# A change to a kernel

A Trainium2 kernel in raw Bass. Each change is traced through the code before it is run; then its result is given, and at the end why.

## The inputs

From the reference program:

~~~python
kernel_name = 'mk_gnn_ffn_d1_gnn_r32_94fe14'
~~~

The reference program's inputs, by name, type and shape:

~~~text
x: float32 [625, 512]
src: int32 [20000]
dst: int32 [20000]
L0_gnn_W: float32 [512, 512]
L0_gnn_b_w: float32 [512]
L0_gnn_a: float32 [1024]
L0_gnn_b_a: float32 []
L0_ffn_Wr: float32 [512, 8]
L0_ffn_br: float32 [8]
L0_ffn_W1: float32 [8, 512, 512]
L0_ffn_b1: float32 [8, 512]
L0_ffn_W2: float32 [8, 512, 512]
L0_ffn_b2: float32 [8, 512]
~~~

## The kernel

This version passes the check below. Parts that the changes do not touch are left out, as marked.

~~~python
from contextlib import ExitStack
import concourse.bass as bass
from concourse import mybir
F32 = mybir.dt.float32
BF16 = mybir.dt.bfloat16
F32R = mybir.dt.float32r
I32 = mybir.dt.int32
U32 = mybir.dt.uint32
ALU = mybir.AluOpType
ACT = mybir.ActivationFunctionType
AX_X = mybir.AxisListType.X
N = 625
D = 512
E = 20000
NE = 8
NB = 5
BP = N // NB
KB = D // 128
EPS = 1e-5
SLOPE = 0.2
MAX_W = 3e38
MIN_DEN = 1e-38
CH = 125
NCH = E // CH
EP = NCH // 2
# ... lines 26 to 29 left out
GN = 100
NG = -(-N // GN)
NP = NG * GN
# ... lines 33 to 49 stand in the diff
OHW = SW + WC
CAP = 128
ROUNDS = -(-N // CAP)
ROW = D + 5
GATE, TOK, MEAN, VAR, RSTD = D, D + 1, D + 2, D + 3, D + 4
HALF = D // 2
BASE_L, SD, SS_HIGH, SS_LOW, LOGIT, ONE = 0, NE, NE + 1, NE + 2, NE + 3, 2 * NE + 3
H0 = ONE + 1
HW0 = H0 + HALF
HXW = HW0 + HALF
AGG0 = NE + 1
NCAT = 3 + NE
# ... lines 62 to 71 left out
def gnn_ffn(nc, x, src, dst, w_gnn, b_w, a, b_a, w_r, b_r, w1, b1, w2, b2, out):
    ctx = ExitStack()
    with ctx:
        offset = {}
        def sb(name, shape, dt=F32):
            offset[name] = -(-nc.sbuf_base // 32) * 32
            return ctx.enter_context(nc.sbuf_tensor(name, shape, dt))
        def over(host, skip, name, shape):
            return nc.alloc_sbuf_tensor_at(name, shape, F32R, offset=offset[host] + 4 * skip)
        def sem(name):
            return ctx.enter_context(nc.semaphore(name))
        rows = sb("rows", [BP, NB, ROW])
        xn = sb("xn", [BP, NB, D])
        xnT = sb("xnT", [128, KB, N])
        hx = sb("hx", [BP, NB, HXW])
        wexp_xsT = sb("wexp_xsT", [128, NB * NP])
        wexp = wexp_xsT[0:BP, :].rearrange("p (k n) -> p k n", k=NB)
        wt_fill = sb("wt_fill", [128, NB * NP])
        fill = wt_fill[:, 0:ROW]
# ... lines 91 to 97 stand in the diff
        cat = sb("cat", [128, KB, NCAT])
        cat_b = sb("cat_b", [128, KB, 2 + NE])
        ba_bc = sb("ba_bc", [BP, 1])
        ba_part = sb("ba_part", [BP, 2])
        bias = wt_fill[0:BP, 2 * 1024 + 128:2 * 1024 + 128 + HXW]
        wxT = wt_fill[0:NCAT, 2 * 1024 + 128 + HXW:2 * 1024 + 128 + HXW + D]
# ... lines 104 to 106 left out
        b1T = sb("b1T", [128, NE * KB])
# ... lines 108 to 139 left out
        ones_f = sb("ones_f", [128, 128])
        ones_b = sb("ones_b", [128, 128], BF16)
        zeros_b = sb("zeros_b", [128, 512], BF16)
        ident = sb("ident", [128, 128])
# ... lines 144 to 147 left out
        stats = sb("stats", [BP, 2, 6])
        mv = sb("mv", [BP, NB, 2])
        rstd1 = sb("rstd1", [BP, NB])
        vare = sb("vare", [BP, 2, NB])
        std1 = sb("std1", [BP, NB])
        base_l = sb("base_l", [BP, NB, NE])
        minus_half = sb("minus_half", [BP, 1])
        shift1 = sb("shift1", [BP, 2, NB])
# ... lines 156 to 175 left out
        pairs = [ctx.enter_context(nc.psum_tensor(f"pair{i}", [128, 2, 512], F32)) for i in range(4)]
        pb = [pairs[i // 2][:, i % 2, :] for i in range(8)]
        turn_bank = [pb[6], pb[7]]
        key_bank = pb[5]
        cols_ps = pb[4][:, 0:3 * KB]
        wrT_ps = pb[3][:, 0:KB * NE]
        b1_ps = pb[0][:, 64:64 + NE * KB]
        wr_ps = pb[3][:, 64:64 + NE]
        const_ps = pb[4][0:BP, 16:16 + 2 + NE]
        wxT_ps = pb[5][0:NCAT, :]
# ... lines 186 to 195 stand in the diff
        over_sum = pb[3][0:1, 64:65]
        xsT_bank = [pb[2], pb[1]]
        near_bank = [pb[2], pb[5]]
        l1_bank = [(pb[3], pb[4]), (pb[5], pb[6])]
        l2_bank = [pb[7], pb[0]]
        x_loaded = [sem(f"x_loaded{b}") for b in range(NB)]
        x_tail_loaded = sem("x_tail_loaded")
# ... lines 203 to 206 left out
        wg_loaded = [sem(f"wg_loaded{k}") for k in range(2)]
# ... lines 208 to 210 left out
        ba_loaded = sem("ba_loaded")
# ... lines 212 to 222 left out
        keys_copied = sem("keys_copied")
        src_paired = sem("src_paired")
        key_d_made = sem("key_d_made")
# ... lines 226 to 231 stand in the diff
        xnT_ready = sem("xnT_ready")
        sdst_done = sem("sdst_done")
        diag_ready = sem("diag_ready")
# ... lines 235 to 238 left out
        b1_turned = sem("b1_turned")
        b1_copied = sem("b1_copied")
        wr_centred = sem("wr_centred")
        cols_turned = sem("cols_turned")
        cols_copied = sem("cols_copied")
        w_turned = sem("w_turned")
        w_turn_copied = sem("w_turn_copied")
        cat_made = sem("cat_made")
        cat_b_made = sem("cat_b_made")
        wx_done = sem("wx_done")
        wx_copied = sem("wx_copied")
# ... lines 250 to 253 left out
        sd_ready = sem("sd_ready")
        leaky_made = sem("leaky_made")
# ... lines 256 to 266 left out
        h_copied = sem("h_copied")
# ... lines 268 to 303 left out
        y_ready = sem("y_ready")
        out_written = sem("out_written")
        block = ctx.enter_context(nc.Block())
# ... lines 307 to 313 stand in the diff
        def _(sp):
            def load_x(b):
                sp.dma_start(rows[0:XW, b, 0:D], x[b * BP:b * BP + XW, :]).then_inc(x_loaded[b], 16)
            sp.dma_start(edge_i[:, 0, :, :], src.rearrange("(p h c) -> p h c", h=2, c=CH)).then_inc(edges_loaded, 16)
            sp.dma_start(rows[XW:BP, :, 0:D],
# ... lines 319 to 331 stand in the diff
                         fill[:, :].unsqueeze(1).to_broadcast([128, NE, ROW])).then_inc(fill_stored, 16)
            def load_weights(r, e):
                n = r * NE + e
                if not (isinstance(n, int) and n < WBUF):
                    sp.wait_ge(l2_done, n - WBUF + 1)
                sp.dma_start(w1_sb[:, e % WBUF, :, :],
                             w1[e].rearrange("(k p) f -> p k f", p=128)).then_inc(w_loaded[e], 16)
                sp.dma_start(w2_sb[:, e % WBUF, :, :],
                             w2[e].rearrange("(k p) f -> p k f", p=128)).then_inc(w_loaded[e], 16)
            def load_slots(r):
                sp.wait_ge(rows_scattered, (r + 1) * (16 * NB))
                for e in (2, 0, 3, 1, *range(4, NE)):
                    sp.dma_start(xs[:, e, :], xs_dram[e * CAP:(e + 1) * CAP, :]).then_inc(xs_loaded[e], 16)
            for e in range(WBUF):
                load_weights(0, e)
            sp.wait_ge(wt_done, NG)
            sp.dma_start(b2_bc, b2.partition_broadcast(128)).then_inc(b2_loaded, 16)
# ... lines 349 to 351 left out
            sp.wait_ge(over_flag, 1)
            more = sp.value_load(flags[0:1, 1:2])
            with sp.If(more != 0):
                with sp.Fori(1, ROUNDS) as r:
                    for e in range(WBUF):
                        load_weights(r, e)
                    sp.wait_ge(out_written, r * (16 * NE))
# ... lines 359 to 362 left out
        def _(pool):
            chain = [0]
            def link(ins):
                chain[0] += 1
                ins.then_inc(pool_chain, 1)
                pool.wait_ge(pool_chain, chain[0])
            nc.gpsimd.memset(ones_f[:, :], 1.0).then_inc(ones_made, 1)
# ... lines 370 to 374 left out
            nc.gpsimd.iota(shift[:, :], pattern=[[window_start(32) - window_start(0), NCH // 32], [156, 4], [39, 4], [20, 2]],
                           base=window_start(0), channel_multiplier=0,
                           allow_small_or_imprecise_dtypes=True).then_inc(consts_made, 1)
            link(nc.gpsimd.memset(minus_half[:, :], -0.5))
            for i, (at, q) in enumerate(SAME_WINDOW):
# ... lines 380 to 382 left out
            link(nc.gpsimd.memset(bias[:, 0:ONE], 0.0))
            nc.gpsimd.memset(bias[:, ONE:ONE + 1], 1.0).then_inc(bias_zeroed, 1)
            nc.gpsimd.memset(wg[:, :, ONE:ONE + 1], 0.0)
# ... lines 386 to 401 stand in the diff
            pool.wait_ge(wx_copied, 1)
# ... lines 403 to 408 stand in the diff
                                    std1[:, :].unsqueeze(2).to_broadcast([BP, NB, NE]), ALU.mult).then_inc(base_scaled, 1)
            nc.gpsimd.iota(rows[:, :, TOK:TOK + 1].bitcast(I32), pattern=[[BP, NB], [0, 1]], base=0, channel_multiplier=1)
            nc.gpsimd.iota(first_slot[:, :], pattern=[[CAP, NE]], base=-int(BASE), channel_multiplier=0,
                           allow_small_or_imprecise_dtypes=True)
            nc.gpsimd.iota(iota_g[:, :], pattern=[[1, GW]], base=0, channel_multiplier=0,
                           allow_small_or_imprecise_dtypes=True)
            link(nc.gpsimd.memset(lower[:, :], 1.0))
# ... lines 416 to 422 stand in the diff
                                        -1.0, ALU.mult, ALU.mult).then_inc(shift_ready, 1)
            slot_bound = pool.to_reg(NE * CAP - 1)
            token_bound = pool.to_reg(N - 1)
            def scatter_rows(r, b):
                pool.wait_ge(slots_ready, r * NB + b + 1)
                pool.sem_inc(pool_gate, 1)
                pool.indirect_dma_start(
                    out=xs_dram, out_offset=bass.IndirectOffsetOnAxis(ap=slot_i[:, b:b + 1].bitcast(U32), axis=0),
                    in_=rows[:, b, :], in_offset=None, bounds_check=slot_bound,
# ... lines 432 to 458 left out
        def _(act):
            act.dma_start(edge_i[:, 1, :, :], dst.rearrange("(p h c) -> p h c", h=2, c=CH)).then_inc(edges_loaded, 16)
            act.dma_start(wr_rows[:, :], w_r.rearrange("(k p) e -> k (p e)", p=128)).then_inc(wr_loaded, 16)
            act.dma_start(col_rows[0:2 * KB, :], a.rearrange("(k p) -> k p", p=128)).then_inc(cols_loaded, 16)
# ... lines 463 to 479 stand in the diff
                act.wait_ge(ba_parts_made, 1)
                for i in range(2):
                    nc.scalar.activation(bias[:, SS_HIGH + i:SS_HIGH + i + 1], const_ps[:, i:i + 1], ACT.Identity,
                                         bias=ba_part[:, i:i + 1])
                nc.scalar.copy(bias[:, LOGIT:LOGIT + NE], const_ps[:, 2:2 + NE]).then_inc(bias_made, 1)
# ... lines 485 to 515 stand in the diff
                    rel = key_d[0:CH, 1, :, 0].rearrange("p (g c) -> p g c", g=8)[:, at, :]
# ... lines 517 to 525 stand in the diff
            for k in range(NB):
                act.wait_ge(h_copied, copies(k, 0))
                nc.scalar.activation(diag[:, k, :], ident[0:BP, 0:BP], ACT.Copy,
                                     scale=hx[:, k, SD:SD + 1]).then_inc(diag_ready, 1)
            def exp_leaky(k):
                act.wait_ge(leaky_made, k + 1)
# ... lines 532 to 540 stand in the diff
                act.wait_ge(w_loaded[e], 32)
                if e < 2:
                    act.wait_ge(h_done, 2 * NB)
                else:
                    act.wait_ge(l2_done, e - 1)
                nc.scalar.copy(w2_hi[e % 2][:, :, :], w2_sb[:, e % WBUF, :, :]).then_inc(w2_hi_made, 1)
            high_w2(0)
            high_w2(1)
            def normalise_row(b):
                act.wait_ge(shift_ready, b + 1)
                nc.scalar.activation(xn[:, b, :], rows[:, b, 0:D], ACT.Identity, bias=shift1[:, 1, b:b + 1],
                                     scale=rows[:, b, RSTD:RSTD + 1]).then_inc(xn2_ready, 1)
            def gate(b):
                act.wait_ge(lmin_ready, b + 1)
                nc.scalar.activation(gate_e[:, b, :], lg[:, b, :], ACT.Exp, bias=lmin[:, b:b + 1], scale=-1.0,
                                     accum_out=gsum[:, b:b + 1]).then_inc(gates_exp, 1)
# ... lines 557 to 582 left out
            def relu(r, e):
# ... lines 584 to 586 left out
                for f in range(2):
                    last = nc.scalar.activation(h1T[:, e % 2, f, :], l1_bank[e % 2][0][:, f * CAP:(f + 1) * CAP], ACT.Relu,
                                                bias=b1T[:, e * KB + f:e * KB + f + 1])
# ... lines 590 to 600 left out
        def _(dve):
            chain = [0]
            def link(ins):
                chain[0] += 1
                ins.then_inc(dve_chain, 1)
                dve.wait_ge(dve_chain, chain[0])
            def make_keys():
                dve.wait_ge(edges_loaded, 2 * 16)
                link(nc.vector.tensor_copy(edge_f[:, :, :, :], edge_i[:, :, :, :]))
                srcf, dstf, hi = edge_f[:, 0, :, :], edge_f[:, 1, :, :], hi_f[:, :, :]
                link(nc.vector.tensor_scalar(hi, srcf, float(BP // 2), 1.0 / BP, ALU.subtract, ALU.mult))
                link(nc.vector.tensor_scalar(hi, hi, ROUND, ROUND, ALU.add, ALU.subtract))
                nc.vector.scalar_tensor_tensor(key_f[:, 0, :, :], hi, -float(BP), srcf, ALU.mult, ALU.add)
                nc.vector.scalar_tensor_tensor(key_f[:, 1, :, :], dstf, float(NB), hi, ALU.mult,
                                               ALU.add).then_inc(keys_made, 1)
# ... lines 616 to 622 stand in the diff
                nc.vector.tensor_copy(cat[:, :, 0], a_dst)
                nc.vector.tensor_scalar(cat[:, :, 1], a_src, 1.0 - SLOPE, None, ALU.mult)
                nc.vector.tensor_scalar(cat[:, :, 2], a_src, SLOPE, None, ALU.mult).then_inc(cat_made, 1)
                link(nc.vector.tensor_tensor(cat_b[:, :, 0], a_dst, a_src, ALU.add))
                dve.wait_ge(wr_summed, 1)
                dve.wait_ge(wr_copied, 1)
                nc.vector.scalar_tensor_tensor(cat[:, :, 3:NCAT], wr_ps.unsqueeze(1).to_broadcast([128, KB, NE]), 1.0 / D,
                                               wr_sb[:, :, :], ALU.mult, ALU.subtract).then_inc(wr_centred, 1)
                link(nc.vector.tensor_tensor(cat_b[:, :, 1], cat_b[:, :, 0], b_col, ALU.mult))
                nc.vector.tensor_scalar(cat_b[:, :, 0], cat_b[:, :, 1], 1.0 - SLOPE, None, ALU.mult)
                dve.wait_ge(wr_centred, 1)
                nc.vector.tensor_tensor(cat_b[:, :, 2:2 + NE], cat[:, :, 3:NCAT],
                                        b_col.unsqueeze(2).to_broadcast([128, KB, NE]), ALU.mult)
                link(nc.vector.tensor_copy(wg[:, :, BASE_L:BASE_L + NE], cat[:, :, 3:NCAT]))
                nc.vector.tensor_scalar(cat_b[:, :, 1], cat_b[:, :, 1], SLOPE, None, ALU.mult).then_inc(cat_b_made, 1)
            make_keys()
            dve.wait_ge(x_tail_loaded, 16)
# ... lines 640 to 648 left out
            def onehots(q):
# ... lines 650 to 652 left out
                to = ring[0:CH, (q % RB) * BAT:(q % RB) * BAT + n, :]
                first, width = WINDOWS[q]
                for s, c0, w, i0 in ((0, 0, SW, 0), (1, SW, width, first)):
                    shape = [CH, n, w // 2, 2]
                    ins = nc.vector.tensor_tensor(
                        to[:, :, c0:c0 + w].rearrange("p c (w t) -> p c w t", t=2),
                        iota_b[0:CH, i0:i0 + w].rearrange("p (w t) -> p w t", t=2).unsqueeze(1).to_broadcast(shape),
                        key_d[0:CH, s, q * BAT:q * BAT + n, :].unsqueeze(2).to_broadcast(shape), ALU.is_equal)
                ins.then_inc(onehots_made, 1)
            def weigh(g, ready, ps, done):
                at = bass.ds(g * GN, GN)
                dve.wait_ge(*ready)
                nc.vector.scalar_tensor_tensor(wt[:, :, at], wexp[:, :, at], MAX_W,
                                               ps[0:BP, 0:GW].rearrange("p (n k) -> p k n", k=NB),
                                               ALU.min, ALU.mult).then_inc(done, 1)
# ... lines 668 to 691 stand in the diff
                if q == SMALL_AFTER:
                    dve.wait_ge(bad_summed, 1)
                    nc.vector.tensor_copy(flags[0:1, 0:1], bad_sum).then_inc(bad_flag, 1)
                for k in LEAKY_AT.get(q, ()):
                    leaky(k)
                for g in WEIGH.get(q, ()):
# ... lines 698 to 706 left out
            with dve.If(outside != 0):
# ... lines 708 to 711 left out
                with dve.Fori(0, NG) as g:
                    with dve.Fori(0, NCH) as c:
                        dve.wait_ge(gen_used, g * NCH + c + 1)
# ... lines 715 to 718 left out
                    nc.vector.tensor_scalar(keyT[0:CH, 1, :], keyT[0:CH, 1, :], -float(GW), None, ALU.add).then_inc(gen_wt, 1)
# ... lines 720 to 724 left out
            def add_gnn(b):
                pair, rden = agg_pair[b % 2], den[:, b % 2, 1:2]
                if b < NB - 1:
# ... lines 728 to 730 left out
                    nc.vector.scalar_tensor_tensor(halves, pair[0:BP, :, AGG0:AGG0 + HALF], rden, halves, ALU.mult,
                                                   ALU.add).then_inc(x2_ready, 1)
# ... lines 733 to 735 left out
                else:
                    dve.wait_ge(agg_half, 1)
                    invert_den(b)
                    for t in range(2):
# ... lines 740 to 742 left out
                        ins = nc.vector.scalar_tensor_tensor(half, pair[0:BP, t, AGG0:AGG0 + HALF], rden, half, ALU.mult, ALU.add)
# ... lines 744 to 750 left out
                nc.vector.tensor_scalar(vare[:, 1, b:b + 1], rows[:, b, VAR:VAR + 1], EPS, None, ALU.add).then_inc(var_ready, 1)
                nc.vector.scalar_tensor_tensor(raw[:, b, :], pair[0:BP, 0, 0:NE], rden, base_l[:, b, :], ALU.mult,
                                               ALU.add).then_inc(raw_ready, 1)
            def choose(b):
                dve.wait_ge(raw_ready, b + 1)
                dve.wait_ge(rstd_ready, NB + b + 1)
# ... lines 757 to 769 left out
            def find_slot(b):
# ... lines 771 to 774 left out
                link(nc.vector.tensor_tensor_reduce(out=prod[:, b, :], in0=rank_bank[0:BP, b * NE:(b + 1) * NE],
                                                    in1=hot[:, b, :], scale=1.0, scalar=BASE, op0=ALU.mult, op1=ALU.add,
                                                    accum_out=rank[:, b:b + 1]))
                link(nc.vector.tensor_scalar(over[:, b:b + 1], rank[:, b:b + 1], BASE + CAP, FAR, ALU.is_ge, ALU.mult))
                nc.vector.scalar_tensor_tensor(slot_i[:, b:b + 1], rank[:, b:b + 1], emin[:, b:b + 1], over[:, b:b + 1],
                                               ALU.add, ALU.add).then_inc(slots_ready, 1)
                nc.vector.scalar_tensor_tensor(slot_f[:, b:b + 1], rank[:, b:b + 1], emin[:, b:b + 1], over[:, b:b + 1],
                                               ALU.add, ALU.add).then_inc(slot_f_ready, 1)
# ... lines 783 to 797 left out
            nc.vector.tensor_reduce(novr[:, :], over[:, :], AX_X, ALU.add).then_inc(over_made, 1)
            dve.wait_ge(over_summed, 1)
            nc.vector.tensor_copy(flags[0:1, 1:2], over_sum).then_inc(over_flag, 1)
            def round_dve(r, step):
# ... lines 802 to 807 left out
                def scale_x(e):
# ... lines 809 to 811 left out
                    nc.vector.tensor_scalar(xs_n[:, e % 2, :], xs[:, e, 0:D], xs[:, e, MEAN:MEAN + 1],
                                            xs[:, e, RSTD:RSTD + 1], ALU.subtract, ALU.mult).then_inc(xs_n_ready, 1)
                def add_b2(e):
                    dve.wait_ge(xs_loaded[e], r * 16 + 16)
                    dve.wait_ge(xs_n_ready, n(e))
                    nc.vector.scalar_tensor_tensor(xs[:, e, 0:D], b2_bc[:, e, :], xs[:, e, GATE:GATE + 1],
                                                   xs[:, e, 0:D], ALU.mult, ALU.add).then_inc(step, 1)
# ... lines 819 to 834 left out
                def finish(e):
                    dve.wait_ge(l2_done, n(e))
                    dve.wait_ge(step, n(e))
                    nc.vector.scalar_tensor_tensor(xs[:, e, 0:D], l2_bank[e % 2][:, :], xs[:, e, GATE:GATE + 1],
                                                   xs[:, e, 0:D], ALU.mult, ALU.add).then_inc(y_ready, 1)
# ... lines 840 to 862 left out
            dve.wait_ge(b1_copied, 1)
# ... lines 864 to 866 left out
            with dve.If(more != 0):
                with dve.Fori(1, ROUNDS) as r:
                    dve.wait_ge(rows_scattered, r * (16 * NB))
                    nc.vector.tensor_scalar(rank[:, :], rank[:, :], -float(CAP), None, ALU.add).then_inc(round_chain, 1)
                    dve.wait_ge(round_chain, r * 4 - 3)
                    nc.vector.tensor_scalar(over[:, :], rank[:, :], BASE + CAP, FAR, ALU.is_ge, ALU.mult).then_inc(round_chain, 1)
                    nc.vector.scalar_tensor_tensor(under[:, :], rank[:, :], BASE, emin[:, :], ALU.is_lt,
                                                   ALU.mult).then_inc(round_chain, 1)
                    dve.wait_ge(round_chain, r * 4 - 1)
                    nc.vector.scalar_tensor_tensor(over[:, :], under[:, :], -FAR, over[:, :], ALU.mult,
                                                   ALU.add).then_inc(round_chain, 1)
                    dve.wait_ge(round_chain, r * 4)
                    nc.vector.tensor_tensor(over[:, :], over[:, :], emin[:, :], ALU.add).then_inc(slot_chain, 1)
                    dve.wait_ge(slot_chain, r)
                    nc.vector.tensor_tensor(slot_i[:, :], over[:, :], rank[:, :], ALU.add).then_inc(slots_ready, NB)
                    round_dve(r, b2_added)
        @block.tensor
        def _(pe):
            def keep_busy(n, bank):
                for _ in range(n):
                    nc.tensor.matmul(bank[:, 0:128], ones_f[:, :], ones_f[:, :], start=True, stop=True,
                                     skip_group_check=True)
# ... lines 889 to 891 left out
            def turn_keys():
                pe.wait_ge(keys_made, 1)
                for s in range(2):
                    for h in range(2):
                        at = s * NCH + h * EP
                        last = nc.tensor.transpose(key_bank[0:CH, at:at + EP], key_f[:, s, h, :], ident[0:EP, 0:EP])
                last.then_inc(keys_turned, 1)
            def turn_x(b):
                pe.wait_ge(xn_ready, b + 1)
                if b >= 2:
                    pe.wait_ge(xnT_ready, b - 1)
                for k in range(KB):
                    last = nc.tensor.transpose(turn_bank[b % 2][:, k * BP:(k + 1) * BP], xn[:, b, k * 128:(k + 1) * 128],
                                               ident[0:BP, 0:BP])
                last.then_inc(xn_turned, 1)
            def turn_columns():
                pe.wait_ge(cols_loaded, 2 * 16)
                nc.tensor.transpose(cols_ps, col_rows[:, :], ident[0:3 * KB, 0:3 * KB]).then_inc(cols_turned, 1)
            def turn_wr():
                pe.wait_ge(wr_loaded, 16)
                for e in range(NE):
                    last = nc.tensor.transpose(wrT_ps[:, e * KB:(e + 1) * KB],
                                               wr_rows[:, :].rearrange("k (p e) -> k e p", e=NE)[:, e, :], ident[0:KB, 0:KB])
                last.then_inc(wr_turned, 1)
            def sum_wr():
                pe.wait_ge(wr_copied, 1)
                for k in range(KB):
                    last = nc.tensor.matmul(wr_ps, ones_f[:, :], wr_sb[:, k, :], start=(k == 0), stop=(k == KB - 1),
                                            skip_group_check=True)
                last.then_inc(wr_summed, 1)
            def turn_b1():
                pe.wait_ge(b1_loaded, 16)
# ... lines 924 to 936 stand in the diff
                pe.wait_ge(cat_made, 1)
                pe.wait_ge(wr_centred, 1)
                pe.wait_ge(keys_copied, 1)
                for j in range(KB):
                    last = nc.tensor.matmul(wxT_ps, cat[:, j, :], w_turn[:, j, :], start=(j == 0), stop=(j == KB - 1))
                last.then_inc(wxT_done, 1)
            def turn_wx():
                pe.wait_ge(wxT_copied, 1)
                pe.wait_ge(bias_made, 1)
                for k in range(KB):
                    last = nc.tensor.transpose(wx_ps[:, k * NCAT:(k + 1) * NCAT], wxT[:, k * 128:(k + 1) * 128],
                                               ident[0:NCAT, 0:NCAT])
                last.then_inc(wx_done, 1)
            def sum_consts():
                pe.wait_ge(cat_b_made, 1)
                pe.wait_ge(w_turn_copied, KB - 1)
                for j in range(KB):
                    last = nc.tensor.matmul(const_ps, ones_f[:, 0:BP], cat_b[:, j, :], start=(j == 0),
                                            stop=(j == KB - 1), skip_group_check=True)
                last.then_inc(consts_summed, 1)
            def project(i):
                b, t = HALVES[i]
                at = slice(HW0, HXW) if t else slice(0, HW0)
# ... lines 960 to 971 stand in the diff
                                            wg[:, k, at], start=(k == 0), stop=(k == KB - 1))
                last.then_inc(h_done, 1)
            def test_windows():
                pe.wait_ge(bad_made, 6)
                pe.wait_ge(b1_copied, 1)
                for t in range(6):
                    last = nc.tensor.matmul(bad_sum, ones_f[0:CH, 0:1], bad[0:CH, t:t + 1], start=(t == 0), stop=(t == 5),
                                            skip_group_check=True)
                last.then_inc(bad_summed, 1)
# ... lines 981 to 1014 stand in the diff
                    pe.wait_ge(bad_flag, 1)
                elif g < NG - 1:
                    pe.wait_ge(h_copied, len(HALVES))
                elif g == NG - 1:
                    pe.wait_ge(wt_done, 1)
            opened = set()
            def count(c):
                s, q = c % RING, c // BAT
                if c % BAT == 0:
                    pe.wait_ge(onehots_made, q + 1)
                lo = window_start(c) + WINDOWS[q][0]
                hi = lo + WINDOWS[q][1]
                after = NG if c == NCH - 1 else max(window_start(c + 1) + WINDOWS[(c + 1) // BAT][0], 0) // GW
                g0, g1 = max(lo, 0) // GW, min(hi - 1, N * NB - 1) // GW
                for g in range(g0, g1 + 1):
                    c0, c1 = max(lo, g * GW, 0), min(hi, (g + 1) * GW, N * NB)
                    if g not in opened:
                        opens_bank(g)
                    ins = nc.tensor.matmul(count_bank[g][0:SW, c0 - g * GW:c1 - g * GW], ring[0:CH, s, 0:SW],
                                           ring[0:CH, s, SW + c0 - lo:SW + c1 - lo], start=g not in opened, stop=False,
                                           skip_group_check=True)
                    opened.add(g)
                    if g == g0 and after > g0:
                        ins.then_inc(counts_done, 1)
                        if g1 == g0 and c % BAT == BAT - 1:
                            pe.sem_inc(onehots_free, 1)
                    elif g == g1 and c % BAT == BAT - 1:
                        ins.then_inc(onehots_free, 1)
            def aggregate(b, k):
                if k == 0:
# ... lines 1045 to 1051 stand in the diff
                        pe.wait_ge(raw_ready, b - 1)
                last = multiply(b, k)
                if k == NB - 1:
                    last.then_inc(agg_done, 1)
            def multiply_half(b, k, t):
                to = agg_pair[b % 2][0:BP, 0, 0:AGG0 + HALF] if t == 0 else agg_pair[b % 2][0:BP, 1, AGG0:AGG0 + HALF]
                at = slice(LOGIT, HW0) if t == 0 else slice(HW0, HXW)
                return nc.tensor.matmul(to, wt[:, k, b * BP:(b + 1) * BP], hx[:, k, at], start=(k == 0), stop=(k == NB - 1))
# ... lines 1060 to 1077 stand in the diff
                pe.wait_ge(wt_done, NG)
                with pe.Fori(0, NG) as g:
                    pe.wait_ge(gen_wt, g * 2 + 1)
                    nc.tensor.matmul(gen_bank[:, :], zeros_b[:, 0:128], zeros_b[:, :], start=True, stop=False,
                                     skip_group_check=True)
                    with pe.Fori(0, NCH) as c:
                        pe.wait_ge(gen_made, g * NCH + c + 1)
# ... lines 1085 to 1091 left out
            def order(b):
# ... lines 1093 to 1095 left out
                to = rank_bank[0:BP, b * NE:(b + 1) * NE]
                for t in range(b):
                    nc.tensor.matmul(to, ones_b[0:BP, 0:BP], hot[:, t, :], start=(t == 0), stop=False)
                nc.tensor.matmul(to, lower[:, :], hot[:, b, :], start=(b == 0), stop=True).then_inc(ranks_done, 1)
# ... lines 1100 to 1132 left out
            nc.tensor.matmul(over_sum, novr[:, :], ones_f[0:BP, 0:1], start=True, stop=True).then_inc(over_summed, 1)
            def round_pe(r):
# ... lines 1135 to 1145 left out
                def layer1(e):
# ... lines 1147 to 1151 left out
                    for f in range(KB):
                        to = l1_bank[e % 2][f // 2][:, (f % 2) * CAP:(f % 2 + 1) * CAP]
# ... lines 1154 to 1160 left out
                def layer2(e, between=None):
# ... lines 1162 to 1165 left out
                    to = l2_bank[e % 2][:, :]
# ... lines 1167 to 1220 left out
~~~

## The check

Each version is built for the chip and then run in the instruction-level simulator with its race detector on. The run must end, and the outputs must be finite and agree with the reference within bounds. A version can fail by a data race, a semaphore race, a deadlock, NaN or inf, wrong values, a read of memory that it has not written, or a refusal by the build. The simulator fills memory that was never written with NaN and refuses most reads of bytes that still belong to an earlier tile.

## Change 1, to the kernel above

~~~diff
--- before.py
+++ after.py
@@ -33,17 +33,15 @@
 GW = GN * NB
 BAT = 10
 NBAT = -(-NCH // BAT)
-PROJECT_AT = {0: ((1, 0),), 1: ((2, 0),), 2: ((3, 0),), 3: ((4, 0),), 4: ((4, 1),)}
-SPREAD_AT = 4
 EARLY_AGG = (152,) * NB
 BUSY_START = 13
 BEFORE_ORDER = 5
-STATS_AT = {0: 2, 1: 3, 2: 4}
-EVICT_AT = {0: (0,), 1: (1,), 2: (2,), 6: (3,), 7: (4,), 8: (5,), 9: (6,), 10: (7,), 11: (8,), 13: (9,)}
-SMALL_AFTER = 9
-LEAKY_AT = {13: (0, 1), 14: (2, 3), 15: (4,)}
+EVICT_AT = {3: (0, 1), 8: (2,), 9: (3,), 10: (4,), 11: (5,), 12: (6,), 14: (7, 8, 9)}
+SMALL_AFTER = 7
+LEAKY_AT = {13: (0, 1), 14: (2, 3, 4)}
 WEIGH = {15: (0, 1, 2, 3, 4)}
 WEIGHED = sum(len(w) for w in WEIGH.values())
+W_TURNS = (2, 3, 0, 1)
 RB = 8
 XW = 112
 RING = RB * BAT
@@ -91,7 +89,6 @@
         wt = wt_fill[0:BP, :].rearrange("p (k n) -> p k n", k=NB)
         diag_tile = sb("diag_tile", [BP, N])
         diag = diag_tile[:, 0:N].rearrange("p (k n) -> p k n", k=NB)
-        sd_all = diag_tile[:, 0:N]
         sd_low = sb("sd_low", [BP, N])
         wg = sb("wg", [128, KB, HXW])
         w_turn = wexp_xsT[:, 0:KB * D].rearrange("p (j n) -> p j n", j=KB)
@@ -186,10 +183,9 @@
         w_turn_bank = [pb[4], pb[0]]
         wx_ps = pb[4][:, 32:32 + KB * NCAT]
         bad_sum = pb[0][0:1, 200:201]
-        h_bank = [pb[1], pb[2], pb[3]]
-        sdst_bank = pb[6]
-        sdst_last = pb[7][:, 0:BP]
-        count_bank = [pb[4], pb[5], pb[0], pb[1], pb[2], pb[3], pb[4]]
+        h_bank = [pb[1], pb[2], pb[4]]
+        sdst = pairs[3][0:BP, :, :].rearrange("p b n -> p (b n)")[:, 0:N]
+        count_bank = [pb[3], pb[5], pb[0], pb[1], pb[2], pb[4], pb[3]]
         gen_bank = pb[4]
         agg_pair = [pairs[3], pairs[0]]
         rank_bank = pb[4]
@@ -226,6 +222,8 @@
         bad_made = sem("bad_made")
         bad_flag = sem("bad_flag")
         xn_ready = sem("xn_ready")
+        mean_ready = sem("mean_ready")
+        squares_ready = sem("squares_ready")
         var_ready = sem("var_ready")
         rstd_ready = sem("rstd_ready")
         xn_turned = sem("xn_turned")
@@ -307,7 +305,7 @@
         def rows_of(t, b, w=D):
             return t[b * BP:(b + 1) * BP, 0:w]
         SPLIT = range(SPLIT_FROM, NE)
-        HALVES = [(0, 1), (1, 1), (2, 1), (3, 1), (0, 0)] + [at for q in sorted(PROJECT_AT) for at in PROJECT_AT[q]]
+        HALVES = [(0, 1), (1, 1), (0, 0), (1, 0), (2, 0), (3, 0), (4, 0), (2, 1), (3, 1), (4, 1)]
         def copies(b, t):
             return HALVES.index((b, t)) + 1
         @block.sync
@@ -319,13 +317,14 @@
                          x.rearrange("(b p) n -> p b n", p=BP)[XW:BP, :, :]).then_inc(x_tail_loaded, 16)
             load_x(0)
             load_x(1)
-            for k in range(2):
-                sp.dma_start(wg[:, 2 * k:2 * k + 2, H0:H0 + D],
-                             w_gnn[k * 256:(k + 1) * 256, :].rearrange("(k p) n -> p k n", p=128)).then_inc(wg_loaded[k], 16)
+            for t in (1, 0):
+                sp.dma_start(wg[:, :, H0 + t * HALF:H0 + (t + 1) * HALF],
+                             w_gnn[:, t * HALF:(t + 1) * HALF].rearrange("(k p) n -> p k n", p=128)).then_inc(wg_loaded[t], 16)
             for b in range(2, NB):
                 load_x(b)
             sp.dma_start(bias[:, H0:HXW], b_w.partition_broadcast(BP)).then_inc(bias_loaded, 16)
             sp.dma_start(br_bc[:, :], b_r.partition_broadcast(BP)).then_inc(br_loaded, 16)
+            sp.dma_start(ba_bc[:, :], b_a.partition_broadcast(BP)).then_inc(ba_loaded, 16)
             sp.dma_start(b1_rows[:, :], b1.rearrange("e (k p) -> (e k) p", p=128)).then_inc(b1_loaded, 16)
             sp.wait_ge(fill_made, 1)
             sp.dma_start(xs_dram.rearrange("(e p) r -> p e r", p=CAP),
@@ -386,16 +385,18 @@
             link(nc.gpsimd.memset(fill[:, :], 0.0))
             nc.gpsimd.memset(fill[:, TOK:TOK + 1].bitcast(I32), NO_TOKEN).then_inc(fill_made, 1)
             def inv_std(b):
-                pool.wait_ge(var_ready, b + 1)
-                link(nc.gpsimd.tensor_tensor(rstd1[:, b:b + 1], vare[:, 0, b:b + 1], minus_half[:, :], ALU.pow))
-                nc.gpsimd.tensor_scalar(shift1[:, 0, b:b + 1], mv[:, b, 0:1], rstd1[:, b:b + 1], -1.0, ALU.mult,
-                                        ALU.mult).then_inc(rstd_ready, 1)
-            inv_std(0)
-            inv_std(1)
+                if b < 2:
+                    pool.wait_ge(var_ready, b + 1)
+                else:
+                    pool.wait_ge(squares_ready, b - 1)
+                    link(nc.gpsimd.tensor_scalar(vare[:, 0, b:b + 1], mv[:, b, 1:2], 1.0 / D, EPS, ALU.mult, ALU.add))
+                nc.gpsimd.tensor_tensor(rstd1[:, b:b + 1], vare[:, 0, b:b + 1], minus_half[:, :], ALU.pow).then_inc(rstd_ready, 1)
+            for b in range(3):
+                inv_std(b)
             pool.wait_ge(ba_loaded, 16)
             nc.gpsimd.tensor_scalar(ba_part[:, 0:1], ba_bc[:, :], 1.0 - SLOPE, None, ALU.mult)
             nc.gpsimd.tensor_scalar(ba_part[:, 1:2], ba_bc[:, :], SLOPE, None, ALU.mult).then_inc(ba_parts_made, 1)
-            for b in range(2, NB):
+            for b in range(3, NB):
                 inv_std(b)
             nc.gpsimd.memset(zeros_b[:, :], 0.0)
             nc.gpsimd.memset(ones_b[:, :], 1.0).then_inc(consts_made, 1)
@@ -403,6 +404,7 @@
             nc.gpsimd.memset(wexp[:, :, N:NP], 0.0).then_inc(consts_made, 1)
             pool.wait_ge(br_loaded, 16)
             nc.gpsimd.tensor_scalar(minus_br[:, :], br_bc[:, :], -1.0, None, ALU.mult).then_inc(minus_br_made, 1)
+            pool.wait_ge(rstd_ready, NB)
             link(nc.gpsimd.tensor_tensor(std1[:, :], vare[:, 0, :], rstd1[:, :], ALU.mult))
             pool.wait_ge(h_copied, 2 * NB)
             nc.gpsimd.tensor_tensor(base_l[:, :, :], hx[:, :, BASE_L:BASE_L + NE],
@@ -416,7 +418,7 @@
             nc.gpsimd.affine_select(out=lower[:, :], in_=lower[:, :], compare_op=ALU.is_gt, fill=0.0,
                                     base=0, pattern=[[1, BP]], channel_multiplier=-1).then_inc(consts_made, 1)
             def inv_std2(b):
-                pool.wait_ge(var_ready, NB + b + 1)
+                pool.wait_ge(var_ready, 2 + b + 1)
                 link(nc.gpsimd.tensor_tensor(rows[:, b, RSTD:RSTD + 1], vare[:, 1, b:b + 1], minus_half[:, :], ALU.pow))
                 pool.sem_inc(rstd_ready, 1)
                 nc.gpsimd.tensor_scalar(shift1[:, 1, b:b + 1], rows[:, b, MEAN:MEAN + 1], rows[:, b, RSTD:RSTD + 1],
@@ -463,17 +465,27 @@
             act.dma_start(col_rows[2 * KB:3 * KB, :], b_w.rearrange("(k p) -> k p", p=128)).then_inc(cols_loaded, 16)
             act.wait_ge(ones_made, 1)
             nc.scalar.activation(warm[:, :], ones_f[0:BP, 0:1], ACT.Exp)
-            def normalise_block(b):
-                act.wait_ge(rstd_ready, b + 1)
-                nc.scalar.activation(xn[:, b, :], rows[:, b, 0:D], ACT.Identity, bias=shift1[:, 0, b:b + 1],
-                                     scale=rstd1[:, b:b + 1]).then_inc(xn_ready, 1)
+            def mean_of(b):
+                act.wait_ge(x_tail_loaded, 16)
+                act.wait_ge(x_loaded[b], 16)
+                nc.scalar.activation(xn[:, b, :], rows[:, b, 0:D], ACT.Copy, scale=1.0 / D,
+                                     accum_out=mv[:, b, 0:1]).then_inc(mean_ready, 1)
+            def centre(b):
+                act.wait_ge(mean_ready, b + 1)
+                nc.scalar.activation(xn[:, b, :], rows[:, b, 0:D], ACT.Identity, bias=mv[:, b, 0:1],
+                                     scale=-1.0).then_inc(xn_ready, 1)
+            def squares_of(b):
+                act.wait_ge(xn_ready, b + 1)
+                nc.scalar.activation(hx[:, b, 0:D], xn[:, b, :], ACT.Square,
+                                     accum_out=mv[:, b, 1:2]).then_inc(squares_ready, 1)
             def copy_xnT(b):
                 act.wait_ge(xn_turned, b + 1)
-                nc.scalar.copy(xnT[:, :, b * BP:(b + 1) * BP],
-                               turn_bank[b % 2][:, 0:KB * BP].rearrange("p (k n) -> p k n", k=KB)).then_inc(xnT_ready, 1)
+                nc.scalar.activation(xnT[:, :, b * BP:(b + 1) * BP],
+                                     turn_bank[b % 2][:, 0:KB * BP].rearrange("p (k n) -> p k n", k=KB), ACT.Copy,
+                                     scale=-1.0).then_inc(xnT_ready, 1)
             def copy_w_turn(j):
                 act.wait_ge(w_turned, j + 1)
-                nc.scalar.copy(w_turn[:, j, :], w_turn_bank[j % 2][:, :]).then_inc(w_turn_copied, 1)
+                nc.scalar.copy(w_turn[:, W_TURNS[j], :], w_turn_bank[j % 2][:, :]).then_inc(w_turn_copied, 1)
             def fill_bias():
                 act.wait_ge(consts_summed, 1)
                 act.wait_ge(bias_zeroed, 1)
@@ -485,31 +497,39 @@
             def copy_wx():
                 act.wait_ge(wxT_done, 1)
                 nc.scalar.copy(wxT[:, :], wxT_ps).then_inc(wxT_copied, 1)
-            act.dma_start(ba_bc[:, :], b_a.partition_broadcast(BP)).then_inc(ba_loaded, 16)
             act.wait_ge(keys_turned, 1)
             nc.scalar.copy(keyT[0:CH, :, :].rearrange("q s (p h) -> q s h p", h=2),
                            key_bank[0:CH, 0:2 * NCH].rearrange("q (s h p) -> q s h p", s=2, h=2)).then_inc(keys_copied, 1)
+            centre(0)
             act.wait_ge(keys_copied, 1)
             nc.scalar.copy(key_d[0:CH, 0, :, :], keyT[0:CH, 0, :].unsqueeze(2).to_broadcast([CH, NCH, 2])).then_inc(src_paired, 1)
+            copy_xnT(0)
+            centre(1)
             act.wait_ge(cols_turned, 1)
             nc.scalar.copy(cols[:, :], cols_ps).then_inc(cols_copied, 1)
             act.wait_ge(wr_turned, 1)
             nc.scalar.copy(wr_sb[:, :, :], wrT_ps.rearrange("p (e k) -> p k e", e=NE)).then_inc(wr_copied, 1)
-            normalise_block(0)
-            normalise_block(1)
-            copy_xnT(0)
             copy_xnT(1)
-            normalise_block(2)
             copy_w_turn(0)
             copy_w_turn(1)
-            copy_xnT(2)
+            mean_of(2)
+            centre(2)
             copy_w_turn(2)
             copy_w_turn(3)
-            normalise_block(3)
+            copy_xnT(2)
+            squares_of(2)
+            mean_of(3)
+            centre(3)
             fill_bias()
+            copy_wx()
             copy_xnT(3)
-            normalise_block(4)
-            copy_wx()
+            act.wait_ge(wx_done, 1)
+            nc.scalar.copy(wg[:, :, SD:SD + NCAT], wx_ps.rearrange("p (k c) -> p k c", k=KB)).then_inc(wx_copied, 1)
+            squares_of(3)
+            mean_of(4)
+            centre(4)
+            copy_xnT(4)
+            squares_of(4)
             act.wait_ge(key_d_made, 1)
             for i, (at, q) in enumerate(SAME_WINDOW):
                 for t in range(2):
@@ -517,9 +537,6 @@
                     nc.scalar.activation(outside_k[0:CH, t, :].rearrange("p (g c) -> p g c", g=8)[:, at, :], rel, ACT.Relu,
                                          bias=bad_limit[0:CH, 2 * i + t:2 * i + t + 1], scale=1.0 if t else -1.0,
                                          accum_out=bad[0:CH, 2 * i + t:2 * i + t + 1]).then_inc(bad_made, 1)
-            act.wait_ge(wx_done, 1)
-            nc.scalar.copy(wg[:, :, SD:SD + NCAT], wx_ps.rearrange("p (k c) -> p k c", k=KB)).then_inc(wx_copied, 1)
-            copy_xnT(4)
             act.wait_ge(b1_turned, 1)
             nc.scalar.copy(b1T[:, :], b1_ps).then_inc(b1_copied, 1)
             act.wait_ge(consts_made, IDENTITY)
@@ -532,9 +549,7 @@
                 nc.scalar.activation(wexp[:, k, 0:N], wexp[:, k, 0:N], ACT.Exp,
                                      bias=hx[:, k, SS_LOW:SS_LOW + 1]).then_inc(wexp_ready, 1)
             act.wait_ge(sdst_done, 1)
-            for to, slope in ((sd_low, SLOPE), (sd_all, 1.0)):
-                nc.scalar.activation(to[:, 0:4 * BP], sdst_bank[0:BP, 0:4 * BP], ACT.Copy, scale=slope)
-                nc.scalar.activation(to[:, 4 * BP:N], sdst_last[0:BP, :], ACT.Copy, scale=slope).then_inc(sd_ready, 1)
+            nc.scalar.activation(sd_low[:, :], sdst, ACT.Copy, scale=SLOPE).then_inc(sd_ready, 1)
             for k in range(NB):
                 exp_leaky(k)
             def high_w2(e):
@@ -616,7 +631,8 @@
             def block_stats(b):
                 dve.wait_ge(x_loaded[b], 16)
                 link(nc.vector.bn_stats(stats[:, b % 2, :], rows[:, b, 0:D]))
-                link(nc.vector.bn_aggr(mv[:, b, :], stats[:, b % 2, :]))
+                nc.vector.bn_aggr(mv[:, b, :], stats[:, b % 2, :]).then_inc(mean_ready, 1)
+                dve.wait_ge(mean_ready, b + 1)
                 nc.vector.tensor_scalar(vare[:, 0, b:b + 1], mv[:, b, 1:2], EPS, None, ALU.add).then_inc(var_ready, 1)
             def build_columns():
                 dve.wait_ge(cols_copied, 1)
@@ -668,24 +684,23 @@
             def weigh_band(g):
                 weigh(g, (counts_done, g + 1), count_bank[g], wt_done)
             def leaky(k):
-                dve.wait_ge(sd_ready, 2)
-                nc.vector.scalar_tensor_tensor(wexp[:, k, 0:N], sd_all, hx[:, k, SS_HIGH:SS_HIGH + 1], sd_low[:, :],
+                dve.wait_ge(sd_ready, 1)
+                nc.vector.scalar_tensor_tensor(wexp[:, k, 0:N], sdst, hx[:, k, SS_HIGH:SS_HIGH + 1], sd_low[:, :],
                                                ALU.add, ALU.max).then_inc(leaky_made, 1)
             def evict_h(i):
                 b, t = HALVES[i]
                 at = slice(HW0, HXW) if t else slice(0, HW0)
                 dve.wait_ge(h_done, i + 1)
+                dve.wait_ge(rstd_ready, b + 1)
                 if i == 0:
                     dve.wait_ge(bias_loaded, 16)
-                elif i == 4:
+                elif i == 2:
                     dve.wait_ge(bias_made, 1)
-                nc.vector.tensor_tensor(hx[:, b, at], h_bank[i % 3][0:BP, 0:at.stop - at.start], bias[:, at],
-                                        ALU.add).then_inc(h_copied, 1)
+                nc.vector.scalar_tensor_tensor(hx[:, b, at], h_bank[i % 3][0:BP, 0:at.stop - at.start], rstd1[:, b:b + 1],
+                                               bias[:, at], ALU.mult, ALU.add).then_inc(h_copied, 1)
             for q in range(NBAT):
                 onehots(q)
-                if q in STATS_AT:
-                    block_stats(STATS_AT[q])
-                if q == 0:
+                if q == 1:
                     build_columns()
                 for i in EVICT_AT.get(q, ()):
                     evict_h(i)
@@ -924,13 +939,15 @@
                 pe.wait_ge(w_turn_copied, KB)
                 nc.tensor.transpose(b1_ps, b1_rows[:, :], ident[0:NE * KB, 0:NE * KB]).then_inc(b1_turned, 1)
             def turn_w(j):
-                for k in range(2):
-                    pe.wait_ge(wg_loaded[k], 16)
                 if j >= 2:
                     pe.wait_ge(w_turn_copied, j - 1)
+                elif j == 0:
+                    pe.wait_ge(cols_copied, 1)
+                at = W_TURNS[j]
+                pe.wait_ge(wg_loaded[at // 2], 16)
                 for k in range(KB):
                     last = nc.tensor.transpose(w_turn_bank[j % 2][:, k * 128:(k + 1) * 128],
-                                               wg[:, k, H0 + j * 128:H0 + (j + 1) * 128], ident[:, :])
+                                               wg[:, k, H0 + at * 128:H0 + (at + 1) * 128], ident[:, :])
                 last.then_inc(w_turned, 1)
             def times_columns():
                 pe.wait_ge(w_turn_copied, KB)
@@ -960,12 +977,10 @@
                 pe.wait_ge(xnT_ready, b + 1)
                 if i >= 3:
                     pe.wait_ge(h_copied, i - 2)
-                if i == 0:
-                    for k in range(2):
-                        pe.wait_ge(wg_loaded[k], 16)
-                elif i == 2:
-                    pe.wait_ge(wr_centred, 1)
-                elif t == 0:
+                if t:
+                    pe.wait_ge(wg_loaded[1], 16)
+                else:
+                    pe.wait_ge(wg_loaded[0], 16)
                     pe.wait_ge(wx_copied, 1)
                 for k in range(KB):
                     last = nc.tensor.matmul(h_bank[i % 3][0:BP, 0:at.stop - at.start], xnT[:, k, b * BP:(b + 1) * BP],
@@ -981,34 +996,14 @@
             def repeat_sdst():
                 for k in range(NB):
                     pe.wait_ge(diag_ready, k + 1)
-                    to = sdst_bank[0:BP, k * BP:(k + 1) * BP] if k < 4 else sdst_last[0:BP, :]
-                    last = nc.tensor.matmul(to, ones_f[0:BP, 0:BP], diag[:, k, :], start=True, stop=True)
+                    for c0, c1 in ((k * BP, min((k + 1) * BP, 512)), (512, (k + 1) * BP)):
+                        if c0 < c1:
+                            last = nc.tensor.matmul(sdst[:, c0:c1], ones_f[0:BP, 0:BP], diag[:, k, c0 - k * BP:c1 - k * BP],
+                                                    start=True, stop=True)
                 last.then_inc(sdst_done, 1)
-            turn_keys()
-            turn_columns()
-            turn_wr()
-            sum_wr()
-            turn_x(0)
-            turn_x(1)
-            project(0)
-            project(1)
-            turn_w(0)
-            turn_w(1)
-            turn_x(2)
-            turn_w(2)
-            turn_w(3)
-            project(2)
-            sum_consts()
-            turn_x(3)
-            times_columns()
-            project(3)
-            turn_wx()
-            turn_x(4)
-            turn_b1()
-            project(4)
             def opens_bank(g):
                 if g == 0:
-                    pe.wait_ge(wx_copied, 1)
+                    pe.wait_ge(wr_centred, 1)
                 elif g == 1:
                     pe.wait_ge(wxT_copied, 1)
                 elif g == 2:
@@ -1045,7 +1040,7 @@
                     pe.wait_ge(wt_done, min(-(-BP * (b + 1) // GN), NG))
                     if b == 0:
                         pe.wait_ge(h_copied, 2 * NB)
-                        pe.wait_ge(sd_ready, 2)
+                        pe.wait_ge(leaky_made, NB)
                     elif b == 1:
                         pe.wait_ge(wt_done, 4)
                     else:
@@ -1060,18 +1055,51 @@
             def multiply(b, k):
                 multiply_half(b, k, 0)
                 return multiply_half(b, k, 1)
-            for c in range(NCH):
-                count(c)
-                if c % BAT == BAT - 1:
-                    if c // BAT == SPREAD_AT:
-                        repeat_sdst()
-                    for at in PROJECT_AT.get(c // BAT, ()):
-                        project(HALVES.index(at))
-                    if c // BAT == 1:
-                        test_windows()
-                for i, at in enumerate(EARLY_AGG):
-                    if at == c:
-                        aggregate(i // NB, i % NB)
+            def count_batch(q):
+                for c in range(q * BAT, min((q + 1) * BAT, NCH)):
+                    count(c)
+                    for i, at in enumerate(EARLY_AGG):
+                        if at == c:
+                            aggregate(i // NB, i % NB)
+            turn_keys()
+            turn_columns()
+            turn_wr()
+            keep_busy(4, pb[0])
+            turn_x(0)
+            keep_busy(3, pb[0])
+            project(0)
+            sum_wr()
+            turn_x(1)
+            turn_w(0)
+            turn_w(1)
+            project(1)
+            turn_w(2)
+            turn_w(3)
+            turn_x(2)
+            count_batch(0)
+            sum_consts()
+            times_columns()
+            turn_x(3)
+            count_batch(1)
+            turn_wx()
+            turn_b1()
+            count_batch(2)
+            test_windows()
+            project(2)
+            turn_x(4)
+            project(3)
+            count_batch(3)
+            project(4)
+            count_batch(4)
+            project(5)
+            count_batch(5)
+            project(6)
+            count_batch(6)
+            repeat_sdst()
+            for i in range(7, 10):
+                project(i)
+            for q in range(7, NBAT):
+                count_batch(q)
             pe.wait_ge(bad_flag, 1)
             outside = pe.value_load(flags[0:1, 0:1])
             with pe.If(outside != 0):
~~~

### Trace

1. The diff in order.
   - Constants: `PROJECT_AT`, `SPREAD_AT` and `STATS_AT` go; `EVICT_AT`, `SMALL_AFTER` (9 to 7) and `LEAKY_AT` change; `W_TURNS = (2, 3, 0, 1)` is new.
   - Buffers: `sd_all` goes. `h_bank` is now pb[1], pb[2], pb[4]. `sdst` spans pb[6] and pb[7]. `count_bank` puts bands 0 and 6 in pb[3] and band 5 in pb[4].
   - Semaphores: `mean_ready` and `squares_ready` are new; `HALVES` is reordered.
   - SP: W loads are split by column half and `ba_bc` moves here.
   - Pool: `inv_std` raises to the power only, `rstd_ready` moves to that instruction, and `inv_std2` waits `var_ready` at 2+b+1.
   - ACT: `mean_of`, `centre`, `squares_of`, a negating `copy_xnT`, a new order, and one `sd_low` copy.
   - DVE: `block_stats` only for early blocks, `leaky` reads PSUM, `evict_h` scales by `rstd1`.
   - PE: `turn_w` waits, `project` waits, a split `repeat_sdst`, `opens_bank(0)`, the aggregate wait, and a fully interleaved call order.

2. W halves. Do the column-half loads match their waits? `wg_loaded[1]` covers H0+256 to H0+511 and `wg_loaded[0]` covers H0 to H0+255. `turn_w(0)` has at=2, columns H0+256 to H0+383, and waits `wg_loaded[1]`; `turn_w(2)` has at=0 and waits `wg_loaded[0]`; `turn_w(3)` has at=1 and the same wait. The copy goes to `w_turn[:, W_TURNS[j], :]`, so rows 2, 3, 0, 1 are filled in that order, and `times_columns` waits for all four. This matches.

3. Statistics. Is the arithmetic and sign right? `mean_of(b)` accumulates x/512, the mean. `centre(b)` gives mean − x. `copy_xnT` multiplies by −1.0, giving x − mean. `squares_of(b)` sums (mean − x)², and Pool applies `1.0 / D, EPS`. `evict_h` multiplies by `rstd1[:, b:b + 1]` before adding the bias. The values agree with the previous normalised form.

4. Counts on `mean_ready`. DVE brings it to 2; ACT's `mean_of(2)` follows `centre(1)`, whose wait is 2, so ACT's increments 3 to 5 come after both DVE ones. `var_ready` ends at 2 in the first phase, since `block_stats` serves b = 0 and 1, so `2 + b + 1` fits. `rstd_ready` reaches 5 from Pool, then `inv_std2` continues at 6.

5. Scratch in `hx`. Could `squares_of(b)` writing `hx[:, b, 0:D]` collide with `evict_h`? The evict waits `rstd_ready, b + 1`; for b=2 that follows Pool's `pool.wait_ge(squares_ready, 1)`, which follows the ACT write. b=4 waits for 5, behind `squares_ready` 3. Ordered.

6. Early PSUM. `turn_w(0)` writes pb[4] after `pe.wait_ge(cols_copied, 1)`, so the read of `cols_ps` is finished. `sum_consts` writes pb[4] after `w_turn_copied` 3, which includes j=2, the last user of pb[4]. `count_bank[0]` is pb[3]; it opens after `wr_centred`, the last DVE read of `wr_ps`. `turn_w(1)` overwrites pb[0] after `keep_busy` on the same PE stream, and matmuls complete in program order by the Trainium skill's TensorE page.

7. PE progress through its new list. `turn_x(0)` needs `centre(0)`; ACT reaches it after the key copy. `project(0)` needs `xnT_ready` 1. `sum_wr` needs `wr_copied`, which ACT issues after `centre(1)`. `turn_x(1)` needs `xn_ready` 2, already made. `turn_w(2)` and `turn_w(3)` need `w_turn_copied` 1 and 2. `turn_x(2)` needs `xn_ready` 3, made by `centre(2)` before `copy_w_turn(2)`. These close.

8. Next, `count_batch(0)` needs `onehots_made` 1 and `wr_centred`; DVE runs `onehots(0)`, `onehots(1)`, `build_columns()`, and its inputs exist. `sum_consts` and `times_columns` follow. On ACT: `copy_w_turn(3)`, `copy_xnT(2)`, `squares_of(2)`, `mean_of(3)`, `centre(3)`, `fill_bias`, `copy_wx`, `copy_xnT(3)`. PE has `turn_x(3)` immediately after `times_columns`, so `xn_turned` reaches 4. `turn_wx` then gives `wx_done`, and ACT copies it and raises `wx_copied`.

9. After that, ACT runs `squares_of(3)`, `mean_of(4)`, `centre(4)`, and `copy_xnT(4)`. The last one executes `act.wait_ge(xn_turned, b + 1)`, which is a wait for 5. The increments of `xn_turned` are one per `turn_x(b)`: blocks 0 to 3 give 4. Where is `turn_x(4)`? PE's list reads `turn_wx()`, `turn_b1()`, `count_batch(2)`, `test_windows()`, `project(2)`, `turn_x(4)`. So ACT needs PE to get past `test_windows()`.

10. Can PE get past it? `test_windows` starts with `pe.wait_ge(bad_made, 6)` and `pe.wait_ge(b1_copied, 1)`. The printed source of `bad_made` is the ACT loop over `SAME_WINDOW`, two increments per entry, filling `bad` columns 2i+t; six columns are read, so all six increments come from it. That loop stands after `copy_xnT(4)` and `squares_of(4)`. The copy of `b1_ps` with `.then_inc(b1_copied, 1)` stands later still. With ACT held at `xn_turned` 5, `bad_made` stays 0 and `b1_copied` stays 0.

11. Could another increment break the cycle? `xn_turned` is raised in `turn_x` only, and the fifth call is behind the wait. ACT's instruction stream is in order; the skill describes ACT as strict FIFO. In the previous version `turn_x(4)` preceded all counting and the bad tests preceded `copy_xnT(4)`, so neither side was blocked. The cycle is PE at `bad_made` 6, ACT at `xn_turned` 5, PE.

12. Remaining places, briefly. `leaky` reads one PSUM tensor (`sdst`) and one SBUF tensor (`sd_low`), a legal pair. `repeat_sdst` splits k=4 at 500 to 512 and 512 to 625, each piece in one bank; for k=3 the second pair is (512, 500), skipped. Agg pair 0 reuses pb[6] and pb[7] after `leaky_made` 5. All lie behind the blocked point.

13. Forecast: the stop at PE `test_windows` against ACT `copy_xnT(4)` does not depend on timing, data or an unprinted bound. The earlier accesses examined are ordered, so no race is expected to be reported first. The run should stop in a mutual wait.

Verdict before the run: it deadlocks (chance of passing: 3 in 100).

### Result

The version deadlocked.

~~~text
DeadlockException: Deadlock detected!
simulate(): machine quiescent with 27 timeline(s) still parked — deadlock:
  core 0 I-1575: parked on SemWait { wait: SyncWait { sync_type: semaphore, id: 137, ant_name: Some("bad_made"), wait_mode: sem_ge_imm, wait_value: Some(6), wait_reg: None }, receive_overhead_ns: 12 }
  core 0 I-213: parked on SemWait { wait: SyncWait { sync_type: semaphore, id: 141, ant_name: Some("squares_ready"), wait_mode: sem_ge_imm, wait_value: Some(3), wait_reg: None }, receive_overhead_ns: 35 }
  core 0 I-457: parked on SemWait { wait: SyncWait { sync_type: semaphore, id: 144, ant_name: Some("xn_turned"), wait_mode: sem_ge_imm, wait_value: Some(5), wait_reg: None }, receive_overhead_ns: 8 }
[cut]
~~~

## Trying a fix

Steps 9 to 11 found this fault. I-1575 is PE at `bad_made` 6, I-457 is ACT at `xn_turned` 5, and I-213 is Pool at `squares_ready` 3, held behind `squares_of(4)`. The rest is cut. `turn_x(4)` must precede `test_windows()`, which must stay before band 2 opens.

~~~diff
--- before.py
+++ after.py
@@ -1085,8 +1085,8 @@
             turn_b1()
             count_batch(2)
-            test_windows()
             project(2)
             turn_x(4)
             project(3)
+            test_windows()
             count_batch(3)
             project(4)
~~~

`project(2)` needs `wx_copied`, `turn_x(4)` needs `xn_ready` 5, and `project(3)` needs `h_copied` 1 from `EVICT_AT[3]`; none needs the window test. ACT then raises `xn_turned`'s dependants, all six `bad_made` and `b1_copied`. DVE needs `bad_summed` only at batch 7. Later evictions fit the eight-batch ring by the printed counts. The risk is a second fault formerly hidden in the PSUM reuse or left-out bounds, which leaves a moderate margin. Chance of passing: 77 in 100.

The patched version passed the check.

The pass confirms that moving `test_windows()` behind `turn_x(4)` and `project(3)` removes the cycle and exposes no second fault. It cures the fault and keeps the interleaving; a chip remains untested. "`turn_x(4)` must precede `test_windows()`" is too strong: moving the `bad` loop and the `b1T` copy ahead of `copy_xnT(4)` would also break the cycle (not run). The forecast's fit to the ring rests on `onehots`' left-out waits.

## Why change 1 failed

The rule comes from the code: each engine's stream stops at its own wait. The Trainium skill's TensorE page adds that ACT is strict FIFO and that PE pulls ahead only LDWEIGHTS. A chip would therefore hang as well (not run).

The trace in hindsight. The forecast was right, by the real cause; steps 9 and 10 decided it.

Step 1 is false in "`inv_std` raises to the power only": for b of 2 and more it also computes `vare` from `mv[:, b, 1:2]` with `1.0 / D, EPS`, as step 3 itself says.

Step 10's six increments are inferred, since the definition of `SAME_WINDOW` is left out; the cycle needs only that they stand after `copy_xnT(4)`. The trace did not name Pool's parked wait for `squares_ready` 3, a consequence of `squares_of(4)` standing behind ACT's wait. The deadlock alone settled nothing about the ordering and arithmetic checks in steps 3, 5 and 12; the patched version ran through those lines and passed in the simulator.

To carry over. When calls on two engines are reordered together, take each wait in a moved call, find where its increments stand on the other engine, and check that nothing before them there waits for a call placed later on the first engine.
